# A change to a kernel

A Trainium2 kernel in raw Bass. Each change is traced through the code before it is run; then its result is given, and at the end why.

## The inputs

From the reference program:

~~~python
kernel_name = 'mk_adaln_d2_jaxref_r4_989a66'
~~~

The reference program's inputs, by name, type and shape:

~~~text
L0_attn_x: float32 [8, 1024, 256]
L0_attn_W_qkv: float32 [256, 768]
L0_attn_W_out: float32 [256, 256]
L0_ffn_w_gate: float32 [704, 256]
L0_ffn_w_up: float32 [704, 256]
L0_ffn_w_down: float32 [256, 704]
L0_c: float32 [8, 256]
L0_wmod: float32 [256, 1536]
L1_attn_W_in: float32 [1024, 256]
L1_attn_conv_w: float32 [512, 1, 4]
L1_attn_conv_b: float32 [512]
L1_attn_W_x: float32 [96, 512]
L1_attn_W_dt: float32 [512, 64]
L1_attn_b_dt: float32 [512]
L1_attn_log_A: float32 [512, 16]
L1_attn_D_param: float32 [512]
L1_attn_W_out: float32 [256, 512]
L1_attn_ln_w: float32 [256]
L1_attn_ln_b: float32 [256]
L1_ffn_base_W: float32 [256, 256]
L1_ffn_base_b: float32 [256]
L1_ffn_shared_A: float32 [16, 256]
L1_ffn_shared_B: float32 [256, 16]
L1_ffn_routed_A: float32 [6, 16, 256]
L1_ffn_routed_B: float32 [6, 256, 16]
L1_ffn_router_W: float32 [6, 256]
L1_ffn_router_b: float32 [6]
L1_c: float32 [8, 256]
L1_wmod: float32 [256, 1536]
~~~

## The kernel

This version passes the check below. Parts that the changes do not touch are left out, as marked.

~~~python
import math
from contextlib import ExitStack
import numpy as np
import concourse.bass as bass
from concourse import mybir
F32 = mybir.dt.float32
BF16 = mybir.dt.bfloat16
I32 = mybir.dt.int32
ALU = mybir.AluOpType
ACT = mybir.ActivationFunctionType
AX = mybir.AxisListType
P = 128
T, D = 1024, 256
KD = D // P
QT = T // P
NH, HD = 16, 16
CH = 512
CT = CH // P
HG = 4
NG = NH // HG
VW = 32
NPART = 3
NPROD = 6
NROW = NPROD * HD
EDGE = 64
# ... lines 26 to 31 stand in the diff
K_PARTS = (0, 1, 0, 2, 0, 1)
class At:
    def __init__(self, base, unroll, k):
        self.base, self.unroll, self.k = base, unroll, k
    def back(self, n):
        return At(self.base, self.unroll, self.k - n)
    def times(self, n, c=0):
        if isinstance(self.base, int):
            return n * (self.base * self.unroll + self.k) + c
        assert n * self.k + c >= 0
        return self.base * (n * self.unroll) + (n * self.k + c)
    def over(self, n, m=1, c=0):
        assert self.unroll % n == 0
        v = m * (self.k // n) + c
        if isinstance(self.base, int):
            return self.base * (m * self.unroll // n) + v
        assert v >= 0
        return self.base * (m * self.unroll // n) + v
def wait(eng, sem, value):
    if not isinstance(value, int) or value > 0:
        eng.wait_ge(sem, value)
# ... lines 53 to 60 left out
def pipeline(eng, step, total, unroll, first, lag):
    for s in range(total + lag):
        step(At(s // unroll, unroll, s % unroll), s < total, s)
def setup(nc, A, S, K):
    sems = []
    with ExitStack() as local:
# ... lines 67 to 71 left out
        B = A["L0_c"].shape[0]
        psT = [local.enter_context(nc.psum_tensor(f"psT{i}", [P, 512], F32)) for i in range(4)]
# ... lines 74 to 81 left out
        id_set, id_done, tr_done, ev_done = sem("id_set"), sem("id_done"), sem("col_tr"), sem("col_ev")
        alp = K["alp"]
        al, alr, edge = sb("al", [P, P]), sb("alr", [P, 2, P]), sb("edge", [P, 2, T], BF16)
        al_in, al_step, edge_set, ones = sem("al_in"), sem("al_step"), sem("edge_set"), sem("ones")
# ... lines 86 to 95 left out
            sp.wait_ge(mod_done, 4)
            sp.dma_start(S["mod"], mod[:, :, :, :]).then_inc(mod_st, 16)
            sp.wait_ge(ones, 2)
            sp.wait_ge(al_step, 5)
            sp.wait_ge(mod_st, 16)
        @block.gpsimd
        def _(pool):
# ... lines 103 to 114 stand in the diff
                               base=own - EDGE, pattern=[[1, T]], channel_multiplier=-EDGE).then_inc(edge_set, 1)
            pool.affine_select(out=k_edge, in_=k_edge, compare_op=ALU.is_ge, fill=0.0,
                               base=own, pattern=[[1, T]], channel_multiplier=-EDGE).then_inc(edge_set, 1)
# ... lines 118 to 124 stand in the diff
            act.activation(sct[:, :, :, :], ct[:, :, :, :], ACT.Silu).then_inc(silu_done, 1)
            act.wait_ge(edge_set, 6)
            for i, rows in enumerate((K["QS"], K["KS"])):
                rows = rows[NROW:KROWS, :, :, :].rearrange("p g h t -> p (g h) t")
                act.activation(rows, edge[NROW:KROWS, i, :].unsqueeze(1).to_broadcast(rows.shape), ACT.Copy).then_inc(ones, 1)
        @block.tensor
        def _(pe):
            pe.wait_ge(silu_done, 1)
            pe.wait_ge(w_in, 32)
            pe.wait_ge(id_done, 1)
# ... lines 135 to 141 left out
            pe.wait_ge(mod_done, 4)
            j = 0
            for (l, v) in ((0, SA), (0, CA), (1, SB), (1, CB)):
                for k in range(KD):
                    if j >= 4:
                        pe.wait_ge(ev_done, j - 3)
                    pe.transpose(psT[j % 4][:, 0:B], mod[:, l, v, k * P:(k + 1) * P], K["ident"][0:B, 0:B]).then_inc(tr_done, 1)
                    j += 1
        @block.vector
        def _(dve):
            dve.memset(edge[:, 0, :], MASKED).then_inc(edge_set, 1)
            dve.memset(edge[:, 1, :], 1.0).then_inc(edge_set, 1)
            dve.wait_ge(edge_set, 5)
            dve.memset(edge[NROW:NROW + 2 * NPART, :, :], 1.0).then_inc(edge_set, 1)
            dve.wait_ge(al_in, 16)
            dve.tensor_copy(alp[:, 0, :], al[:, :]).then_inc(al_step, 1)
            dve.wait_ge(al_step, 1)
            dve.tensor_tensor(alr[:, 0, :], al[:, :], alp[:, 0, :], ALU.subtract).then_inc(al_step, 1)
            dve.wait_ge(al_step, 2)
            dve.tensor_copy(alp[:, 1, :], alr[:, 0, :]).then_inc(al_step, 1)
            dve.wait_ge(al_step, 3)
# ... lines 163 to 165 left out
            for l in range(2):
# ... lines 167 to 171 left out
                dve.tensor_scalar(sgn[:, l, :, :], gates, 0.0, 2.0, ALU.is_ge, ALU.mult).then_inc(mod_sgn, 1)
# ... lines 173 to 177 left out
                dve.scalar_tensor_tensor(out=gates, in0=sgn[:, l, :, :], scalar=-1.0, in1=gates, op0=ALU.add, op1=ALU.mult).then_inc(mod_done, 1)
                dve.tensor_scalar(scales, scales, 1.0, None, ALU.add).then_inc(mod_done, 1)
# ... lines 180 to 186 left out
def load_unit(sp, S, K, g, b):
    for j in range(NPROD):
        for dst, parts, off in ((K["QS"], Q_PARTS, 0), (K["KS"], K_PARTS, D)):
            src = S["parts"][parts[j], off + g * HG * HD:off + (g + 1) * HG * HD, bass.ds(b * T, T)]
            sp.dma_start(dst[j * HD:(j + 1) * HD, g, :, :], src.rearrange("(h c) t -> c h t", c=HD)).then_inc(S["unit_in"][g], 16)
    sp.dma_start(K["V"][:, g, :, :], S["v"][bass.ds(b * T, T), g * HG * VW:(g + 1) * HG * VW].rearrange("(t p) c -> p t c", p=P)).then_inc(S["unit_in"][g], 16)
def project_qkv(nc, A, S, K):
    sems = []
    with ExitStack() as local:
# ... lines 196 to 202 left out
        B = A["L0_attn_x"].shape[0]
# ... lines 204 to 234 left out
        def _(sp):
# ... lines 236 to 240 left out
            def step(f, g, c):
# ... lines 242 to 245 left out
                if f is not None and isinstance(f.base, int) and f.base == 0 and f.k == 1:
                    for g_ in range(NG):
                        for p in range(NPART):
                            sp.dma_start(K["KS"][NROW + p:NROW + p + 1, g_, :, :], K["alp"][g_ * HG * QT:(g_ + 1) * HG * QT, p, :]).then_inc(S["alp_put"], 16)
# ... lines 250 to 267 left out
        def _(dve):
            for t, value in ((half, -0.5), (eps, EPS), (minus, -1.0)):
                dve.memset(t[:, :], value).then_inc(half_set, 1)
            for sl in range(2):
                dve.memset(v[:, sl, :, :, HD:HD + 1], 1.0).then_inc(ones_set, 1)
                dve.memset(v[:, sl, :, :, HD + 1:VW], 0.0).then_inc(ones_set, 1)
# ... lines 274 to 310 left out
        def _(pool):
            pool.wait_ge(half_set, 3)
            def step(f, g, c):
# ... lines 314 to 318 left out
                pool.tensor_tensor(rstd[:, sl, :], mv[:, sl, :, 1], eps[:, :], ALU.add).then_inc(rs_step, 1)
# ... lines 320 to 326 left out
        def _(act):
            act.wait_ge(ones_set, 4)
            def coarse(c, m):
                wait(act, qk_done, c.times(4, m + 1))
                act.activation(part[:, c.k % 2, 0, m, :], qk[:, m, :], ACT.Copy, scale=HD ** -0.5 if m < 2 else 1.0).then_inc(hi_done, 1)
# ... lines 332 to 334 left out
            def step(f, g, c):
# ... lines 336 to 351 left out
                if c is not None:
# ... lines 353 to 356 left out
                    act.activation(v[:, c.k % 2, :, :, 0:HD], vp[:, :, :].rearrange("p t (h c) -> p t h c", c=HD), ACT.Copy).then_inc(v_done, 1)
# ... lines 358 to 387 left out
def bank_pieces(last):
    pieces = []
    for i in range(QT):
        W = (QT - i) * P
# ... lines 392 to 396 left out
def attend(nc, A, S, K):
    sems = []
    with ExitStack() as local:
# ... lines 400 to 406 left out
        B = A["L0_attn_x"].shape[0]
        NQ = HG * QT
        total = B * NG
        R0 = NROW
        NDMA = 2 * NPROD + 1
        RING = 3
        QS, KS, V = K["QS"], K["KS"], K["V"]
# ... lines 414 to 417 left out
        Gc = sb("b_Gc", [P, 2, 2, NQ])
        MAXES, EXPS = bank_pieces(True), bank_pieces(False)
# ... lines 420 to 427 left out
        rden = sb("b_rden", [P, QT, HG])
        pS = ps("b_pS", [P, RING, CH])
        pT = ps("b_pT", [P, RING, CH])
        pO = ps("b_pO", [P, T])
# ... lines 432 to 434 left out
        s_mm, s_max, g_tr, g_ev, g_step, g_joined, gc_set, g_parts = (
            sem(n) for n in ("s_mm", "s_max", "g_tr", "g_ev", "g_step", "g_joined", "gc_set", "g_parts"))
        g_put = [sem(f"g_put{g}") for g in range(NG)]
        t_mm, p_done, p_masked, pv_done, passed = sem("t_mm"), sem("p_done"), sem("p_masked"), sem("pv_done"), sem("passed")
        oT_out, o_tr, r_done, o_done, o_st = sem("oT_out"), sem("o_tr"), sem("r_done"), sem("o_done"), [sem("o_st0"), sem("o_st1")]
# ... lines 440 to 456 left out
        LAST = At(B - 1, NG, NG - 1)
        def is_diagonal(piece):
            i, c, heads, w = piece
# ... lines 460 to 466 left out
        def _(sp):
            for half in range(2):
                sp.sem_inc(o_st[half], 16)
            def load(m):
                wait(sp, pv_done, m.times(QT, -QT * (NG - 1)))
                load_unit(sp, S, K, m.k % NG, m.over(NG))
            def put_maxima(m):
                g, sl = m.k % NG, m.k % 2
                wait(sp, g_parts, m.times(1, 1))
                for p in range(NPART):
                    sp.dma_start(QS[R0 + NPART + p:R0 + NPART + p + 1, g, :, :], gp[:, sl, p, :]).then_inc(g_put[g], 16)
            def store(u):
                if u.k % 2:
                    half, b = u.k % NG // 2, u.over(NG)
                    wait(sp, o_done, u.times(1, 1))
                    sp.dma_start(S["o"][bass.ds(b * T, T), half * P:(half + 1) * P].rearrange("(t p) c -> p t c", p=P),
                                 O[:, :, half * P:(half + 1) * P]).then_inc(o_st[half], 16)
            def step(m, u):
                if m is not None and (not isinstance(m.base, int) or m.base * NG + m.k + 1 < total):
                    load(At(m.base, NG, m.k + 1))
                joined = joined_before(m, u)
                if joined is not None:
                    put_maxima(joined)
                turned = turned_before(u)
                if turned is not None:
                    store(turned)
            units(sp, step)
            store(LAST)
# ... lines 495 to 497 left out
        def _(pool):
            def split(m):
                g, sl = m.k % NG, m.k % 2
                if not (isinstance(m.base, int) and m.base * NG + m.k < 2):
                    wait(pool, g_put[(m.k - 2) % NG], m.back(2).over(NG, 16 * NPART, 16 * NPART))
                wait_before(pool, g_ev, m.times(1, 1), passed)
                pool.tensor_copy(gp[:, sl, 0, :], gT[:, sl, :]).then_inc(g_step, 1)
                wait(pool, g_step, m.times(3, 1))
                pool.tensor_tensor(gr[:, sl, :], gT[:, sl, :], gp[:, sl, 0, :], ALU.subtract).then_inc(g_step, 1)
                wait_before(pool, g_step, m.times(3, 2), passed)
                pool.tensor_copy(gp[:, sl, 1, :], gr[:, sl, :]).then_inc(g_step, 1)
                wait(pool, g_step, m.times(3, 3))
                pool.tensor_tensor(gp[:, sl, 2, :], gr[:, sl, :], gp[:, sl, 1, :], ALU.subtract).then_inc(g_parts, 1)
            def drop_masked(u, j):
                i, c, heads, w = EXPS[j]
                t = Ps[:, i - SMALL, :, :] if i >= SMALL else Pr[:, i % 2, :, :]
                own = t[:, heads[0]:heads[-1] + 1, c * CH + w - P:c * CH + w]
                wait_before(pool, p_done, u.times(NE_, j + 1), passed)
                pool.affine_select(out=own, in_=own, compare_op=ALU.is_ge, fill=0.0,
                                   base=0, pattern=[[0, len(heads)], [-1, P]], channel_multiplier=1).then_inc(p_masked, 1)
            def step(m, u):
                joined = joined_before(m, u)
                for j in range(NE_):
                    if j == G_AT and joined is not None:
                        split(joined)
                    if u is not None and j in DIAGONALS:
                        drop_masked(u, j)
            units(pool, step)
        @block.tensor
        def _(pe):
            pe.wait_ge(alp_put, 16 * NPART * NG)
            def scores(u, j):
                g, (i, c, heads, w) = u.k % NG, EXPS[j]
                kt = QT - 1 - i
                place = j if j < G_AT else j + 1
                wait(pe, p_done, u.times(NE_, sum((r if r < G_AT else r + 1) <= place - RING for r in range(NE_)) if place >= RING else j - RING + 1))
                if place == G_AT % RING:
                    wait(pe, g_ev, u.times(1, 1))
                if place == G_AT + RING:
                    after = 2 if not isinstance(u.base, int) or u.base * NG + u.k + 1 < total else 1
                    wait(pe, g_ev, u.times(1, after))
                for n, h in enumerate(heads):
                    p = pT[:, place % RING, n * w:(n + 1) * w]
                    last = pe.matmul(p, KS[0:KROWS, g, h, kt * P:(kt + 1) * P], QS[0:KROWS, g, h, c * CH:c * CH + w], start=True, stop=True)
                last.then_inc(t_mm, 1)
            def scores_for_max(m, j):
                g, (qt, c, heads, w) = m.k % NG, MAXES[j]
                wait(pe, s_max, m.times(NM, j - RING + 1))
                first = qt * P + c * CH
                for n, h in enumerate(heads):
                    p = pS[:, j % RING, n * w:(n + 1) * w]
                    last = pe.matmul(p, QS[0:R0 + NPART, g, h, qt * P:(qt + 1) * P], KS[0:R0 + NPART, g, h, first:first + w], start=True, stop=(c > 0))
                    if c == 0:
                        last = pe.matmul(p[:, 0:P], K["ident_bf"][:, :], K["mask_qk"][:, :], start=False, stop=True)
                last.then_inc(s_mm, 1)
            def values(u, i, c):
                g, kt = u.k % NG, QT - 1 - i
                if c == 0:
                    wait(pe, p_masked, u.times(ND, sum(EXPS[j][0] <= i for j in DIAGONALS)))
                    if i == 0:
                        wait(pe, o_done, u.times(1, 0))
                w = min(CH, (kt + 1) * P - c * CH)
                for h in range(HG):
                    last = pe.matmul(pO[h * VW:(h + 1) * VW, c * CH:c * CH + w], V[:, g, kt, h * VW:(h + 1) * VW],
                                     weights(i, h, c, w), start=(i == 0), stop=(i == QT - 1), skip_group_check=True)
                if (c + 1) * CH >= (kt + 1) * P:
                    last.then_inc(pv_done, 1)
            def turn_maxima(m, u):
                wait(pe, g_joined, m.times(1, 1))
                if u is not None:
                    wait(pe, p_done, u.times(NE_, G_AT - RING + 1))
                pe.transpose(pT[0:NQ, G_AT % RING, 0:P], G[:, m.k % 2, :], K["ident"][:, :]).then_inc(g_tr, 1)
            def turn(u):
                wait(pe, oT_out, u.times(1, 1))
                for t in range(QT):
                    last = pe.transpose(pO[:, t * P:(t + 1) * P], OT[:, t * P:(t + 1) * P], K["ident"][:, :])
                last.then_inc(o_tr, 1)
            VALUES = {12: (0, 0), 14: (0, 1), 18: (1, 0), 20: (1, 1), 24: (2, 0), 25: (2, 1), 29: (3, 0), 30: (3, 1), 33: (4, 0)}
            LATE_VALUES = {0: 5, 1: 6, 2: 7}
            def step(m, u):
                turned, joined = turned_before(u), joined_before(m, u)
                if m is not None:
                    wait(pe, s_in[m.k % NG], m.over(NG, 16 * NDMA, 16 * NDMA))
                if u is not None:
                    wait(pe, g_put[u.k % NG], u.over(NG, 16 * NPART, 16 * NPART))
                for j in range(NM):
                    if j == G_AT and joined is not None:
                        turn_maxima(joined, u)
# ... lines 586 to 589 left out
                    if turned is not None and j in LATE_VALUES:
                        values(turned, LATE_VALUES[j], 0)
                    if turned is not None and j == 6:
                        turn(turned)
# ... lines 594 to 596 left out
            for i in LATE_VALUES.values():
                values(LAST, i, 0)
            turn(LAST)
        @block.scalar
        def _(act):
            def lift(u):
                wait(act, pv_done, u.times(QT, QT))
                wait(act, o_tr, u.times(1, 0))
                act.activation(OT[:, :], pO[:, :], ACT.Copy).then_inc(oT_out, 1)
            def lift_maxima(m):
                wait(act, g_tr, m.times(1, 1))
                wait(act, g_parts, m.times(1, -1))
                act.activation(gT[:, m.k % 2, :], pT[0:NQ, G_AT % RING, 0:P], ACT.Copy).then_inc(g_ev, 1)
            def step(m, u):
                turned, joined = turned_before(u), joined_before(m, u)
                for j in range(NE_):
                    if j == G_AT:
                        if turned is not None:
                            lift(turned)
                        if joined is not None:
                            lift_maxima(joined)
                    if u is not None:
                        i, c, heads, w = EXPS[j]
                        place = j if j < G_AT else j + 1
                        wait(act, t_mm, u.times(NE_, j + 1))
                        t = Ps[:, i - SMALL, :, :] if i >= SMALL else Pr[:, i % 2, :, :]
                        act.activation(t[:, heads[0]:heads[-1] + 1, c * CH:c * CH + w],
                                       pT[:, place % RING, 0:len(heads) * w].rearrange("p (h w) -> p h w", w=w), ACT.Exp).then_inc(p_done, 1)
            units(act, step)
            lift(LAST)
        @block.vector
        def _(dve):
            dve.memset(Gc[:, :, :, :], -MASKED).then_inc(gc_set, 1)
            dve.wait_ge(gc_set, 1)
            def normalise(u):
                g = u.k % NG
                o = pO[:, :].rearrange("p (t h c) -> p t h c", h=HG, c=VW)
                wait(dve, o_tr, u.times(1, 1))
                dve.reciprocal(rden[:, :, :], o[:, :, :, HD]).then_inc(r_done, 1)
                wait(dve, r_done, u.times(1, 1))
                if g % 2 == 0:
                    wait(dve, o_st[g // 2], u.over(NG, 16, 16))
                dve.tensor_tensor(O[:, :, g * HG * HD:(g + 1) * HG * HD].rearrange("p t (h c) -> p t h c", h=HG), o[:, :, :, 0:HD],
                                  rden[:, :, :].unsqueeze(3).to_broadcast([P, QT, HG, HD]), ALU.mult).then_inc(o_done, 1)
            def step(m, u):
                turned = turned_before(u)
                for j, (qt, c, heads, w) in enumerate(MAXES):
                    if m is not None:
                        wait(dve, s_mm, m.times(NM, j + 1))
                        dve.tensor_reduce(Gc[:, m.k % 2, c, :].rearrange("p (h t) -> p h t", t=QT)[:, heads[0]:heads[-1] + 1, qt],
                                          pS[:, j % RING, 0:len(heads) * w].rearrange("p (h w) -> p h w", w=w),
                                          AX.X, ALU.max, negate=True).then_inc(s_max, 1)
                    if j == 8 and turned is not None:
                        normalise(turned)
                if m is not None:
                    wait(dve, s_max, m.times(NM, NM))
                    wait(dve, g_tr, m.times(1, -1))
                    dve.tensor_tensor(G[:, m.k % 2, :], Gc[:, m.k % 2, 0, :], Gc[:, m.k % 2, 1, :], ALU.min).then_inc(g_joined, 1)
            units(dve, step)
            normalise(LAST)
    release(nc, sems)
FB = 16
FF = 704
KF = -(-FF // P)
FR = FF - (KF - 1) * P
ROUND = 1.5 * 2.0 ** 22
DOWN = 1.0 - 2.0 ** -23
EXPONENT = 0x7F800000
def blocks(t):
    return t.rearrange("p (b e) -> p b e", e=FB)
def spread(s, n):
    return s.unsqueeze(2).to_broadcast([s.shape[0], n // FB, FB])
def prepare(nc, A, S, K):
    sems = []
    with ExitStack() as local:
# ... lines 672 to 678 left out
        w_out, base, acat = sb("wout", [P, KD, 512]), sb("base", [P, KD, D]), sb("acat", [118, D])
        bcat = sb("bcat", [P, KD, 7, 16])
        W = max(KF * D, KD * FF)
        amax, scale, inv = sb("amax", [P, W // FB]), sb("scale", [P, W // FB]), sb("inv", [P, W // FB])
        v, e = sb("v", [P, W]), sb("e", [P, W])
        psT = [local.enter_context(nc.psum_tensor(f"w_psT{i}", [P, 512], F32)) for i in range(8)]
# ... lines 685 to 697 left out
        for r in range(KD):
            for k in range(4):
                turns.append((w_out[:, r, k * P:(k + 1) * P], K["w_outT"][:, k, r * P:(r + 1) * P]))
            for k in range(KD):
                turns.append((base[:, r, k * P:(k + 1) * P], K["baseT"][:, k, r * P:(r + 1) * P]))
# ... lines 703 to 718 left out
        def _(sp):
# ... lines 720 to 731 left out
            sp.dma_start(base[:, :, :], A["L1_ffn_base_W"].rearrange("(r p) k -> p r k", p=P)).then_inc(turn_in, 16)
# ... lines 733 to 741 left out
        def _(pe):
            pe.wait_ge(turn_in, 16 * (14 + KD * NQB))
            for j, (src, dst) in enumerate(turns):
# ... lines 745 to 749 left out
                pe.transpose(psT[j % 8][0:cols, 0:rows], src, K["ident"][0:rows, 0:rows]).then_inc(tr, 1)
        @block.scalar
        def _(act):
            for j, (src, dst) in enumerate(turns):
                rows, cols = src.shape
                act.wait_ge(tr, j + 1)
                turned = psT[j % 8][0:cols, 0:rows]
                if len(dst.shape) == 3:
                    turned = turned.rearrange("p (i q) -> p i q", q=QB)
                act.activation(dst, turned, ACT.Copy).then_inc(ev, 1)
# ... lines 760 to 765 left out
        def _(dve):
# ... lines 767 to 774 left out
            for w, n in ((gate, KF * D), (up, KF * D), (down, KD * FF)):
# ... lines 776 to 786 left out
                dve.tensor_tensor(blocks(w), blocks(v[:, 0:n]), spread(scale[:, 0:m], n), ALU.mult).then_inc(q_done, 1)
# ... lines 788 to 790 left out
def feed_forward(nc, A, S, K):
    sems = []
    with ExitStack() as local:
# ... lines 794 to 800 left out
        B = A["L0_attn_x"].shape[0]
# ... lines 802 to 820 left out
        o_tr, oT_done, wo_mm, gated_d, x1_done = sem("o_tr"), sem("oT"), sem("wo_mm"), sem("gated"), sem("x1")
# ... lines 822 to 836 left out
        def _(sp):
            sp.dma_start(w_o[:, :, :], A["L0_attn_W_out"].rearrange("(k p) n -> p k n", p=P)).then_inc(w_in, 16)
            def load(n):
                if n.k % QT == 0:
                    wait(sp, h_done, n.times(1, -QT))
                    sp.dma_start(mrow[:, n.k // QT % 2, :, :].rearrange("p v d -> p (v d)"),
                                 S["mod"][bass.ds(n.over(QT), 1), 0, GA:GB, :].rearrange("b v d -> b (v d)").to_broadcast([P, 3 * D])).then_inc(m_in[n.k // QT % 2], 16)
                wait(sp, o_tr, n.times(1, 1 - OS))
# ... lines 845 to 847 left out
            def step(a, e, n_, d, b, h_, q, c, o_):
                if a is not None:
# ... lines 850 to 855 left out
                    if a.k % QT == 2:
                        m = a.back(2)
                        wait(sp, x2_d, m.times(1, -QT))
                        sp.dma_start(gbrow[:, m.k // QT % 2, :], S["mod"][bass.ds(m.over(QT), 1), 0, GB, :].to_broadcast([P, D])).then_inc(gb_in[m.k // QT % 2], 16)
# ... lines 860 to 866 left out
        def _(pe):
            pe.wait_ge(w_in, 16)
            def step(a, e, n_, d, b, h_, q, c, o_):
# ... lines 870 to 873 left out
                if a is not None:
# ... lines 875 to 877 left out
                    last.then_inc(o_tr, 1)
# ... lines 879 to 913 left out
        def _(act):
            act.wait_ge(half_s, 4)
            def step(a, e, n_, d, b, h_, q, c, o_):
# ... lines 917 to 922 left out
                if a is not None:
                    wait(act, o_tr, a.times(1, 1))
# ... lines 925 to 929 left out
                if n_ is not None:
                    wait(act, rs_done, n_.times(1, 1))
                    wait(act, h_step, n_.times(1, -1))
                    act.activation(xn[:, n_.k % 2, :], x[:, n_.k % XS, :], ACT.Identity, bias=nmr[:, n_.k % 2, :], scale=rstd[:, n_.k % 2, :]).then_inc(xn_done, 1)
# ... lines 934 to 939 left out
                if h_ is not None:
                    wait(act, he_d, h_.times(1, 1))
                    act.activation(he[:, h_.k % 2, :], he[:, h_.k % 2, :], ACT.Relu, bias=floor[:, :], scale=ROUND).then_inc(hm_d, 1)
            run(act, step)
        @block.gpsimd
        def _(pool):
# ... lines 946 to 948 left out
            def step(a, e, n_, d, b, h_, q, c, o_):
# ... lines 950 to 953 left out
                if n_ is not None:
# ... lines 955 to 959 left out
                    pool.tensor_tensor(h[:, sl, :], h[:, sl, :], row(n_, SB), ALU.add).then_inc(h_done, 1)
                if d is not None:
                    sl = d.k % 2
                    wait(pool, xm_d, d.times(1, 1))
                    pool.tensor_tensor(xv[:, sl, :], xv[:, sl, :], xe[:, sl, :], ALU.add).then_inc(xt_d, 1)
# ... lines 965 to 969 left out
                if o_ is not None:
                    wait(pool, og_d, o_.times(1, 1))
                    pool.tensor_tensor(x[:, o_.k % XS, :], x[:, o_.k % XS, :], out_g[:, o_.k % 2, :], ALU.add).then_inc(x2_d, 1)
                if e is not None:
# ... lines 974 to 976 left out
                    pool.tensor_tensor(rstd[:, sl, :], mv[:, sl, 1:2], eps[:, :], ALU.add).then_inc(rs_step, 1)
# ... lines 978 to 982 left out
                if a is not None:
                    wait(pool, gated_d, a.times(1, 1))
                    pool.tensor_tensor(x[:, a.k % XS, :], x[:, a.k % XS, :], gated[:, a.k % 2, :], ALU.add).then_inc(x1_done, 1)
            run(pool, step)
        @block.vector
        def _(dve):
            def step(a, e, n_, d, b, h_, q, c, o_):
                sa, se, sd, sh, so = (0 if t is None else t.k % 2 for t in (a, e, d, h_, o_))
                if d is not None:
                    wait(dve, h_done, d.times(1, 1))
                    dve.tensor_reduce(xa[:, sd, :], blocks(h[:, sd, :]), AX.X, ALU.max, apply_absolute_value=True).then_inc(xa_d, 1)
# ... lines 994 to 1000 left out
                if h_ is not None:
                    wait(dve, hh_d, h_.times(1, 1))
                    dve.tensor_reduce(ha[:, sh, :], blocks(hh[:, sh, :]), AX.X, ALU.max, apply_absolute_value=True).then_inc(ha_d, 1)
                if d is not None:
                    wait(dve, xs_d, d.times(1, 1))
                    dve.reciprocal(xi[:, sd, :], xs[:, sd, :]).then_inc(xr_d, 1)
# ... lines 1007 to 1013 left out
                if h_ is not None:
                    wait(dve, hs_d, h_.times(1, 1))
                    dve.reciprocal(hi[:, sh, :], hs[:, sh, :]).then_inc(hr_d, 1)
# ... lines 1017 to 1022 left out
                if d is not None:
                    wait(dve, xv_d, d.times(1, 1))
                    dve.tensor_scalar(xe[:, sd, :].bitcast(I32), xv[:, sd, :].bitcast(I32), EXPONENT, None, ALU.bitwise_and).then_inc(xe_d, 1)
# ... lines 1026 to 1031 left out
                if h_ is not None:
                    wait(dve, hv_d, h_.times(1, 1))
                    dve.tensor_scalar(he[:, sh, :].bitcast(I32), hv[:, sh, :].bitcast(I32), EXPONENT, None, ALU.bitwise_and).then_inc(he_d, 1)
                if o_ is not None:
                    wait(dve, gb_in[o_.k // QT % 2], o_.over(2 * QT, 16, 16))
                    wait(dve, dn_mm, o_.times(1, 1))
                    wait(dve, x2_d, o_.times(1, -1))
                    dve.tensor_tensor(out_g[:, so, :], p_dn[:, :], gbrow[:, o_.k // QT % 2, :], ALU.mult).then_inc(og_d, 1)
# ... lines 1040 to 1042 left out
                if a is not None:
                    wait(dve, m_in[a.k // QT % 2], a.over(2 * QT, 16, 16))
# ... lines 1045 to 1064 left out
QB = 32
# ... lines 1066 to 1071 left out
def state_space(nc, A, S, K):
    sems = []
    with ExitStack() as local:
# ... lines 1075 to 1081 left out
        B = A["L0_attn_x"].shape[0]
# ... lines 1083 to 1292 left out
        def _(act):
# ... lines 1294 to 1338 left out
            def turned(f, k):
# ... lines 1340 to 1379 left out
            def below(q, m):
# ... lines 1381 to 1384 left out
                act.activation(dt[:, q.k % 2, m, :], p, ACT.Relu, bias=b_dt[:, m, :], scale=-1.0).then_inc(act_read, 1)
            def grow(q):
                d = dt[:, q.k % 2, :, :]
                wait(act, act_read, q.times(NF, DT + MD))
                act.activation(d, d, ACT.Exp, bias=v_max[:, :], scale=-1.0).then_inc(exp_d, 1)
            def step_size(q):
                d = dt[:, q.k % 2, :, :]
                wait(act, exp_d, q.times(1, 1))
                act.activation(d, d, ACT.Ln, bias=growth[:, :], scale=GROWTH).then_inc(dt_d, 1)
# ... lines 1394 to 1409 left out
        def _(pool):
            pool.wait_ge(set_up, 1)
            def weigh(c, n):
# ... lines 1413 to 1417 left out
                pool.tensor_tensor(h[:, n % HS, :, :], h[:, n % HS, :, :], Cn[:, j % 2, :].unsqueeze(1).to_broadcast([P, MD, CH]), ALU.mult).then_inc(hC_pool, 1)
            def unit(c, e, n):
# ... lines 1420 to 1426 left out
                for j in range(2):
                    wait(pool, scanned, c.times(NS * MD, MD * (n - 2) + 2 * j + 2))
                    pool.tensor_tensor(dBu[:, n % 2, 2 * j:2 * j + 2, :], dtu[:, c.k % 2, 2 * j:2 * j + 2, :],
                                       Bn[:, n // BG % 2, n % BG, :].unsqueeze(1).to_broadcast([P, 2, CH]), ALU.mult).then_inc(dBu_d, 1)
                if n - 2 in POOL_C:
                    weigh(c, n - 2)
            def scale_bias(f, j):
                wait(pool, stat, f.times(4, 2 * j + 2))
                wait(pool, xn1 if j == 0 else xn2, f.times(1, 0))
                pool.tensor_tensor(rstd[:, j, :], mv[:, j, :, 1], eps[:, :], ALU.add).then_inc(rs_step, 1)
# ... lines 1437 to 1441 left out
            def shift(f):
# ... lines 1443 to 1446 left out
                pool.tensor_tensor(h1[:, :, :], x[:, :, :], row(f, SA), ALU.add).then_inc(h1_d, 1)
# ... lines 1448 to 1452 left out
            def finish(e):
                wait(pool, e_in, e.times(32, 32))
                wait(pool, ag_d, e.times(2, 2))
                pool.tensor_tensor(x2e[:, :, :], x2e[:, :, :], h1e[:, :, :], ALU.add).then_inc(x3_d, 1)
# ... lines 1457 to 1459 left out
        def _(dve):
            for t, value in ((half, -0.5), (eps, EPS), (minus, -1.0), (growth, GROWTH), (v_max, V_MAX)):
                dve.memset(t[:, :], value).then_inc(const, 1)
            for i in range(3):
                dve.tensor_copy(pick[32 * i:32 * i + 32, :], K["ident_bf"][0:32, 0:32]).then_inc(const, 1)
            for i in range(NQB):
                dve.tensor_copy(eye[i * QB:(i + 1) * QB, :], K["ident"][0:QB, 0:QB]).then_inc(const, 1)
            dve.wait_ge(w_in, 16 * 7)
            dve.wait_ge(const, 9 + NQB)
            dve.tensor_scalar(b_dt[:, :, :], b_dt[:, :, :], -1.0, V_MAX, ALU.mult, ALU.add).then_inc(const, 1)
            for m in range(MD):
                dve.tensor_scalar(diag[:, m, :], eye[:, :], Dp[:, m, :], None, ALU.mult).then_inc(const, 1)
                for j in range(TAPS):
                    dve.tensor_scalar(cdiag[:, m, j, :], K["ident"][:, :], conv_w[:, m, j:j + 1], None, ALU.mult).then_inc(const, 1)
# ... lines 1474 to 1476 left out
            def scan(c, e, n):
# ... lines 1478 to 1483 left out
                for m in range(MD):
# ... lines 1485 to 1488 left out
                    dve.tensor_tensor_scan(h[:, n % HS, m, :], dA[:, m % 2, :], dBu[:, n % 2, m, :], start, ALU.mult, ALU.add).then_inc(scanned, 1)
            def weigh(c, n):
# ... lines 1491 to 1494 left out
                dve.tensor_tensor(h[:, n % HS, :, :], h[:, n % HS, :, :], pC[:, :].unsqueeze(1).to_broadcast([P, MD, CH]), ALU.mult).then_inc(hC_dve, 1)
# ... lines 1496 to 1553 left out
def experts(nc, A, S, K):
    sems = []
    with ExitStack() as local:
# ... lines 1557 to 1563 left out
        B = A["L0_attn_x"].shape[0]
# ... lines 1565 to 1589 left out
        def _(sp):
            sp.dma_start(rb[:, :], A["L1_ffn_router_b"].rearrange("(o e) -> o e", o=1).to_broadcast([P, NE])).then_inc(rb_in, 16)
            def load(n):
                wait(sp, stored[n % XS], n // XS * 16)
                sp.dma_start(x[:, n % XS, :, :], S["x3"][n * CH:(n + 1) * CH, :].rearrange("(t p) d -> p t d", p=P)).then_inc(x_in[n % XS], 16)
                if n % 2 == 0:
                    wait(sp, og_d, n - 2 * (GS - 1))
                    sp.dma_start(gate[:, n // 2 % GS, :], S["mod"][n // 2:n // 2 + 1, 1, GB, :].to_broadcast([P, D])).then_inc(g_in[n // 2 % GS], 16)
# ... lines 1598 to 1660 left out
        def _(pool):
            pool.wait_ge(const, 8)
            def step(f, g_, d, c):
                if f is not None:
# ... lines 1665 to 1667 left out
                    pool.tensor_tensor(rstd[:, sl, :], mv[:, sl, :, 1], eps[:, :], ALU.add).then_inc(rs_step, 1)
# ... lines 1669 to 1673 left out
                if c is not None:
                    wait(pool, og_d, c + 1)
                    pool.tensor_tensor(x[:, c % XS, :, :], x[:, c % XS, :, :], og[:, c % 2, :, :], ALU.add).then_inc(out_d, 1)
            chunks(step)
        @block.vector
        def _(dve):
# ... lines 1680 to 1688 left out
            def step(f, g_, d, c):
# ... lines 1690 to 1700 left out
                if d is not None:
                    wait(dve, a_mm, d + 1)
                    wait(dve, ex_d, d)
                    dve.tensor_tensor(lg[:, :, :], p_a[:, d % 2, :, NA:NA + NE], rb[:, :].unsqueeze(1).to_broadcast([P, CT, NE]), ALU.add).then_inc(soft, 1)
# ... lines 1705 to 1707 left out
                    dve.tensor_reduce(mx[:, :], lg[:, :, :], AX.X, ALU.max).then_inc(soft, 1)
# ... lines 1709 to 1728 left out
                if g_ is not None:
# ... lines 1730 to 1732 left out
                    dve.tensor_scalar(hT[:, g_ % HS_, 0, :], p_tr[:, 0, :], K["cb1"][:, 0, b:b + 1], K["sb1"][:, 0, b:b + 1], ALU.mult, ALU.add)
# ... lines 1734 to 1740 left out
                if g_ is not None:
                    dve.tensor_scalar(hT[:, g_ % HS_, 1, :], p_tr[:, 1, :], K["cb1"][:, 1, b:b + 1], K["sb1"][:, 1, b:b + 1], ALU.mult, ALU.add).then_inc(hT_d, 1)
                if d is not None:
# ... lines 1744 to 1750 left out
                    picked(dve.tensor_reduce(wsum[:, :], w[:, :, :], AX.X, ALU.add))
                    pick_wait()
                    picked(dve.tensor_scalar(wsum[:, :], wsum[:, :], 1e-6, None, ALU.add))
                    pick_wait()
                    picked(dve.reciprocal(wsum[:, :], wsum[:, :]))
# ... lines 1756 to 1758 left out
                    dve.tensor_tensor(hw[:, d % 2, :, RK:NA].rearrange("p t (e r) -> p t e r", r=RK), p_a[:, d % 2, :, RK:NA].rearrange("p t (e r) -> p t e r", r=RK),
                                      w[:, :, :].unsqueeze(3).to_broadcast([P, CT, NE, RK]), ALU.mult).then_inc(hw_d, 1)
                if c is not None:
# ... lines 1762 to 1764 left out
                    dve.tensor_tensor(og[:, c % 2, :, :], p_o[:, :, :], gate[:, c // 2 % GS, :].unsqueeze(1).to_broadcast([P, CT, D]), ALU.mult).then_inc(og_d, 1)
# ... lines 1766 to 1770 left out
          "L1_ffn_shared_B", "L1_ffn_routed_A", "L1_ffn_routed_B", "L1_ffn_router_W", "L1_ffn_router_b", "L1_c", "L1_wmod"]
def build(nc, A, out):
    B = A["L0_attn_x"].shape[0]
    S = {"out": out.rearrange("b t d -> (b t) d")}
    for name, shape, dt in (("mod", [B, 2, 6, D], F32), ("parts", [NPART, 2 * D, B * T], BF16), ("v", [B * T, NH * VW], F32),
                            ("o", [B * T, D], F32), ("x2", [B * T, D], F32), ("x3", [B * T, D], F32), ("r", [B * T, D], F32), ("bs", [NS, B * T], F32)):
        S[name] = nc.dram_tensor("scratch_" + name, shape, dt, kind="Internal").ap()
# ... lines 1778 to 1784 stand in the diff
            S["unit_in"] = [nc.alloc_semaphore(name=f"unit_in{g}") for g in range(NG)]
            S["alp_put"] = nc.alloc_semaphore(name="alp_put")
            setup(nc, A, S, K)
            project_qkv(nc, A, S, K)
            attend(nc, A, S, K)
        K.update(kept(ctx, {"w_inT": ([P, KD, 2 * DN], F32), "w_xT": ([P, MD, DR + 2 * NS], F32), "w_dtT": ([DR, DN], F32), "w_outT": ([P, MD, D], F32),
                            "baseT": ([P, KD, D], F32), "acatT": ([P, KD, NA + NE], F32), "bcatT": ([NHW, D], F32)}))
        with ExitStack() as first:
            K.update(kept(first, {"guT": ([P, KD, 2 * FF], F32), "downT": ([P, KF, D], F32)}))
# ... lines 1794 to 1797 left out
def alibi_rows():
    slopes = np.array([2.0 ** (-8.0 * (h + 1) / NH) for h in range(NH)], dtype=np.float32).astype(np.float64)
    return (-slopes[:, None] * (np.arange(T) - T // 2)[None, :]).reshape(NH * QT, P).astype(np.float32)
# ... lines 1801 to 1817 left out
~~~

## The check

Each version is built for the chip and then run in the instruction-level simulator with its race detector on. The run must end, and the outputs must be finite and agree with the reference within bounds. A version can fail by a data race, a semaphore race, a deadlock, NaN or inf, wrong values, a read of memory that it has not written, or a refusal by the build. The simulator fills memory that was never written with NaN and refuses most reads of bytes that still belong to an earlier tile. The race detector takes semaphore waits and drains, with what follows from them, as order. Queue order serves between TensorE's matmuls and transposes, except in the row-tile case below; on another engine it does not order a compute instruction's write after an earlier compute instruction's read, whatever the distance. It also counts as data races, when nothing orders them, two engines on one PSUM bank and 32-partition quadrant, reads included; two matmuls from different row tiles of one tiling mode into one bank and quadrant; and two Pool instructions in which different Q7 cores both read or both write the same 16 partitions, the cores being counted from each operand's start partition. A wait on an engine's compute instruction covers its earlier compute instructions. Most reads of SBUF or PSUM bytes last written under another tensor's name are refused, padding included.

## Change 1, to the kernel above

~~~diff
--- before.py
+++ after.py
@@ -23,9 +23,10 @@
 NPROD = 6
 NROW = NPROD * HD
 EDGE = 64
-NEDGE = T // EDGE
+NEDGE = 0
 KROWS = NROW + 2 * NPART + NEDGE
 MASKED = -1.0e30
+CAP = 1
 EPS = 1e-5
 SA, CA, GA, SB, CB, GB = range(6)
 Q_PARTS = (0, 0, 1, 0, 2, 1)
@@ -103,12 +104,15 @@
             pool.memset(K["ident"][:, :], 0.0).then_inc(id_set, 1)
             pool.memset(K["ident_bf"][:, :], 0.0).then_inc(id_set, 1)
             pool.memset(K["mask_qk"][:, :], 0.0).then_inc(id_set, 1)
-            pool.wait_ge(id_set, 3)
+            pool.memset(K["cap"][:, :], CAP).then_inc(id_set, 1)
+            pool.wait_ge(id_set, 4)
             for t in ("ident", "ident_bf"):
                 pool.affine_select(out=K[t][:, :], in_=K[t][:, :], compare_op=ALU.not_equal, fill=1.0,
                                    base=0, pattern=[[-1, P]], channel_multiplier=1).then_inc(id_done, 1)
             pool.affine_select(out=K["mask_qk"][:, :], in_=K["mask_qk"][:, :], compare_op=ALU.is_ge, fill=MASKED,
                                base=0, pattern=[[1, P]], channel_multiplier=-1).then_inc(id_done, 1)
+            pool.affine_select(out=K["cap"][:, :], in_=K["cap"][:, :], compare_op=ALU.is_ge, fill=0.0,
+                               base=0, pattern=[[-1, P]], channel_multiplier=1).then_inc(id_done, 1)
             q_edge, k_edge, own = edge[:, 0, :], edge[:, 1, :], (NROW + 2 * NPART) * EDGE
             pool.wait_ge(edge_set, 2)
             pool.affine_select(out=q_edge, in_=q_edge, compare_op=ALU.is_ge, fill=0.0,
@@ -118,7 +122,7 @@
             pool.wait_ge(edge_set, 4)
             pool.affine_select(out=k_edge, in_=k_edge, compare_op=ALU.is_ge, fill=0.0,
                                base=EDGE - 1 - own, pattern=[[-1, T]], channel_multiplier=EDGE).then_inc(edge_set, 1)
-            pool.wait_ge(id_done, 3)
+            pool.wait_ge(id_done, 4)
         @block.scalar
         def _(act):
             act.wait_ge(c_in, 16 * 2 * KD)
@@ -513,8 +517,7 @@
                 t = Ps[:, i - SMALL, :, :] if i >= SMALL else Pr[:, i % 2, :, :]
                 own = t[:, heads[0]:heads[-1] + 1, c * CH + w - P:c * CH + w]
                 wait_before(pool, p_done, u.times(NE_, j + 1), passed)
-                pool.affine_select(out=own, in_=own, compare_op=ALU.is_ge, fill=0.0,
-                                   base=0, pattern=[[0, len(heads)], [-1, P]], channel_multiplier=1).then_inc(p_masked, 1)
+                pool.tensor_tensor(own.bitcast(I32), own.bitcast(I32), K["cap"][:, :].unsqueeze(1).to_broadcast([P, len(heads), P]), ALU.mult).then_inc(p_masked, 1)
             def step(m, u):
                 joined = joined_before(m, u)
                 for j in range(NE_):
@@ -1778,7 +1781,7 @@
     with ExitStack() as ctx:
         def kept(stack, shapes):
             return {n: stack.enter_context(nc.sbuf_tensor(n, shape, dt)) for n, (shape, dt) in shapes.items()}
-        K = kept(ctx, {"ident": ([P, P], F32), "ident_bf": ([P, P], BF16), "mask_qk": ([P, P], BF16),
+        K = kept(ctx, {"ident": ([P, P], F32), "ident_bf": ([P, P], BF16), "mask_qk": ([P, P], BF16), "cap": ([P, P], I32),
                        "sa0": ([P, KD, B], F32), "ca0": ([P, KD, B], F32), "sb1": ([P, KD, B], F32), "cb1": ([P, KD, B], F32)})
         with ExitStack() as rows:
             K.update(kept(rows, {"QS": ([P, NG, HG, T], BF16), "KS": ([P, NG, HG, T], BF16), "V": ([P, NG, QT, HG * VW], F32), "alp": ([P, NPART, P], BF16)}))
~~~

### Trace

1. The hunks in order.
- `NEDGE` goes from 16 to 0, so `KROWS` goes from 96+6+16=118 to 102. `CAP = 1` is new.
- Setup, Pool: a memset of `K["cap"]` counts on `id_set` (now 4), and a fourth `affine_select` counts on `id_done`.
- Setup, Pool's last wait: `id_done` 3 becomes 4.
- `drop_masked`: `affine_select` on `own` becomes an I32 `tensor_tensor` multiply by `K["cap"]`, still with `p_masked` +1.
- `build`: `cap`, `[P, P]` I32, adds 512 bytes per partition.

2. Rows after `KROWS`=102. ScalarE copies `edge[NROW:KROWS, i, :]`, rows 96..101, into QS and KS. DVE's `dve.memset(edge[NROW:NROW + 2 * NPART, :, :], 1.0)` follows `edge_set` 5, and ScalarE waits for `edge_set` 6. All six edge increments remain: 2 memsets, Pool's 3 selects, 1 memset. Rows 96..98 of KS are then written from `alp`, and rows 99..101 of QS by `put_maxima`. The other side of each holds 1.0. `scores` reads exactly 0..101, so every row has a writer. Closed.

3. Semaphores in setup. Pool's `id_set` increments are three old memsets plus one, and `pool.wait_ge(id_set, 4)` matches. The selects give 2+1+1=4 on `id_done`. PE waits for `id_done` 1, still the first select, on `ident`. The cap select is in place after its memset has been waited for, and the final `pool.wait_ge(id_done, 4)` covers it before the later use by the same engine. Closed.

4. The content of `cap`. The select keeps 1 where `p - col >= 0` and writes 0 elsewhere. The old select on `own` had pattern `[[0, len(heads)], [-1, P]]` and multiplier 1: the same condition, for every head. Broadcasting cap with `unsqueeze(1)` gives `[P, heads, P]`, the shape of `own`. In the piece the partition is the key and the column is the query, so key >= query is kept. `mask_qk` agrees: its partition is the query and it keeps `col - p >= 0`. This attention looks at keys at or after the query.

5. Is the multiply legal and exact enough? Both inputs and the output are SBUF operands of 4 bytes, and `weights` feeds matmuls beside the F32 `V`. The declaration of `Ps` and `Pr` is left out. The Trainium skill's GPSIMD Engine Reference gives exact integer arithmetic to the 32-bit add only, and says the ordinary elementwise path computes in fp32. A weight near 0.5 has bits 0x3F000000, about 2^30. Rounding that to 24 bits loses up to 32 units of the weight's last place, about 4e-6 relative. If the multiply does round so, this touches only diagonal weights and gives a small error. Multiplying by 0 gives 0 even for the bits 0x7F800000, read as the integer 2139095040. A masked inf would therefore be cleared here, with no inf times 0.

6. Ordering of the multiply. `wait_before(pool, p_done, u.times(NE_, j + 1), passed)` precedes it as before. `values` waits for `p_masked` through `u.times(ND, ...)`, and one increment per diagonal remains. In and out are the same elements, on the same cores. Cap is read-only in `attend`. No new race appears.

7. What did the removed rows do? Rows 102..117 paired `edge` index 0 (value `MASKED`, cut by selects) with `edge` index 1 (value 1.0, cut). The Q rows select queries with `T index - EDGE*r' - EDGE >= 0`, where r' is the row less 102. For row r', `base=own - EDGE` gives t >= 64(r'+1). The K row keeps t in [64r', 64r'+63]: `base=own` gives t >= 64r', and `EDGE - 1 - own` with -t gives t <= 64r'+63. So a key of 64-block r' received -1e30 for every query in a later 64-block. Before the change, a diagonal piece of 128 therefore reached Exp unmasked only at query-key distances up to 63. Now the distances go up to 127.

8. How large is the Exp input? `alibi_rows` gives `-slope * (k - 512)`, and head 0 has slope 2^(-0.5)=0.70711. `scores_for_max` masks earlier keys with `mask_qk`, so the maximum M covers only keys >= query. At query 127 and key 0 of a tile, the bias exceeds the query's own diagonal bias by 127·0.70711 = 89.80. At distance 126 it is 89.10. The fp32 Exp overflows above 88.72. Before the change the largest was 63·0.70711 = 44.5, well inside. The choice of `EDGE` 64 fits this bound.

9. Does content stop the overflow? Write raw(q,k) for the dot product and M' for the max over k>=q of raw - slope(k-q). The exponent is 89.80 + raw(q,k0) - M'. Overflow needs raw(q,k0) - M' > -1.08. Distance 127 occurs once per tile for head 0, so 8 times per batch. Distance 126 occurs twice per tile and needs more than -0.38. The inputs are not printed, so no single pair is certain. The slope decay confines M' to a few nearby keys, so M' exceeds a typical raw by about one spread. Across 8·B tiles with three pairs each, some pair very likely passes. The middle trips repeat this for every g=0 unit. Groups 1 to 3 have slopes of at most 2^(-2.5), or 22.5 at distance 127, and stay finite.

10. Where is the inf met? ScalarE's `act.activation(t[...], pT[...], ACT.Exp)` writes it into `Ps` or `Pr`, before `drop_masked` runs. The multiply clears the masked entry afterwards, so the output would be finite. The inf still exists in SBUF as an fp32 result of an instruction. The int view protects only Pool's own read. Whether the simulator stops at such a write is not shown in the kernel, but the check lists NaN or inf among the ways to fail.

11. Space: 512 bytes more per partition against totals that cannot be formed from the printed lines. Skipped.

12. Weighing. Synchronisation, initialised rows and the mask's content close. The 4e-6 rounding of diagonal weights is a weak risk. The first fault expected is overflow of Exp at distances 126 and 127 for head 0, since the edge rows that kept the exponent under about 45 are gone. The forecast is an inf on the way. The main doubt is whether an inf erased before any float read is caught.

Verdict before the run: it produces NaN or inf (chance of passing: 33 in 100).

### Result

The version produced NaN or inf.

~~~text
NonfiniteError: dt.float32@b_pT_set+1024:[[1536, 128], [1, 512]]_acted has 3 nonfinite elements, 0.00457763671875%
~~~

## Trying a fix

Steps 8 to 10 found this fault. `b_pT_set+1024` is slot 2 of `pT`, since 2·`CH` is 1024; `[[1536, 128], [1, 512]]` is its whole slot, and 3 of 65536 elements of the `_acted` tile are nonfinite. One repair is to mask those scores before `ACT.Exp`.

~~~diff
--- before.py
+++ after.py
@@ -542,5 +542,7 @@
                 for n, h in enumerate(heads):
                     p = pT[:, place % RING, n * w:(n + 1) * w]
-                    last = pe.matmul(p, KS[0:KROWS, g, h, kt * P:(kt + 1) * P], QS[0:KROWS, g, h, c * CH:c * CH + w], start=True, stop=True)
+                    last = pe.matmul(p, KS[0:KROWS, g, h, kt * P:(kt + 1) * P], QS[0:KROWS, g, h, c * CH:c * CH + w], start=True, stop=(j not in DIAGONALS))
+                    if j in DIAGONALS:
+                        last = pe.matmul(p[:, w - P:w], K["mask_qk"][:, :], K["ident_bf"][:, :], start=False, stop=True)
                 last.then_inc(t_mm, 1)
             def scores_for_max(m, j):
~~~

With `mask_qk` stationary and `ident_bf` moving, the product has key on the partition and query on the column, so -1e30 lands exactly where key < query and Exp gives 0. The last `P` columns are those that `drop_masked` treats. `last` still carries the one `t_mm` increment, and `NEDGE` stays 0. The main risk is the integer multiply, which now finds zeros there but may round kept weights by 4e-6; a small one is the left-out definition of `DIAGONALS`. Chance of passing: 82 in 100.

The patched version passed the check.

The run confirms that masking before `ACT.Exp` cures the fault; the patched version was not run on a chip. `NEDGE` stays 0, and no semaphore order is added. `DIAGONALS` is defined in left-out lines; the forecast names that risk. The run, with the I32 multiply still in place, ends within the bounds. For masked entries that multiply is now redundant, since Exp already gives 0.

## Why change 1 failed

The deciding rule is the range of fp32: `mask_qk` keeps keys behind the query out of the subtracted maximum, so nothing bounds their exponent above. The check fails on a nonfinite result of `ACT.Exp`, even one that a later instruction clears. Before the change, rows 102 to 117 added `MASKED` inside the score matmul.

On a chip (not run) the code points to no harm. The I32 multiply by 0 turns even 0x7F800000 into 0 before `values` waits on `p_masked`; the Trainium skill's GPSIMD Engine Reference puts ordinary elementwise work in fp32, where that integer is finite.

The trace in hindsight. The forecast was right. Steps 7 and 8 decided it. Step 9 rested on a guess about the dot products, as the inputs are not printed; the message shows that some scores do overflow, though it names no pair. Step 10's doubt, whether an inf that is cleared later is caught, is also settled: it is reported at Exp. The I32 multiply from step 5 did not fail the check: the patched version keeps it and passed.

To carry over. When a change removes additive mask rows ahead of an Exp and keeps only a mask after it, compute the largest exponent of the masked entries, bias included, against 88.72, since the maximum subtracted does not cover them.
